# Stage counts of the routing generator in the steady-state loop of a two-layer graph-attention and top-2 mixture-of-experts kernel

A Trainium2 kernel in Tile, reviewed for correctness before it was run.

## The reference

~~~python
import numpy as np
import jax
import jax.numpy as jnp
def _softmax(x, axis=-1):
    return jax.nn.softmax(x, axis=axis)
def _gelu(x):
    return jax.nn.gelu(x, approximate=True)
def _silu(x):
    return jax.nn.silu(x)
def _sigmoid(x):
    return jax.nn.sigmoid(x)
def _layernorm(x, axis=-1, eps=1e-5):
    m = jnp.mean(x, axis=axis, keepdims=True)
    v = jnp.var(x, axis=axis, keepdims=True)
    return (x - m) / jnp.sqrt(v + eps)
def _scatter_add(tgt, idx, src, axis=0):
    return tgt.at[idx].add(src)
def _segment_sum(src, seg, n):
    return jax.ops.segment_sum(src, seg, n)
kernel_name = 'mk_adj_ffn_d2_adj_256_032f1b'
def setup_inputs(seed: int = 0):
    np.random.seed(seed)
    _w = jnp.asarray
    def _rec_inputs():
        import jax
        import jax.numpy as jnp
        _gk = jax.random.key(seed)
        x = -0.0002928 + 1 * jax.random.normal(jax.random.fold_in(_gk, 1), (128, 64, 256), jnp.float32)
        _w = (1.0 + jnp.arange(64, dtype=jnp.float32)) ** -0.5
        _w = _w / _w.mean()
        _pij = jnp.clip(0.125 * _w[:, None] * _w[None, :], 0.0, 1.0)
        _a = jax.random.uniform(jax.random.fold_in(_gk, 2), (128, 64, 64)) < _pij
        adj = _a.astype(jnp.int32)
        return x, adj
    x, adj = _rec_inputs()
    def _L0_gnn_setup():
        import jax, jax.numpy as jnp
        import numpy as np
        NEG_BIG = -9000000000000000.0
        key = jax.random.key(seed)
        k_h, k_adj, k_W, k_a = jax.random.split(key, 4)
        B, N, F_in, F_out = (8, 2048, 256, 256)
        h = jax.random.normal(k_h, (B, N, F_in), dtype=jnp.float32)
        adj = jax.random.randint(k_adj, (B, N, N), 0, 2, dtype=jnp.int32)
        gain = 1.414
        lim_W = gain * np.sqrt(6.0 / (F_in + F_out))
        W = jax.random.uniform(k_W, (F_in, F_out), dtype=jnp.float32, minval=-lim_W, maxval=lim_W)
        lim_a = gain * np.sqrt(6.0 / (2 * F_out + 1))
        a = jax.random.uniform(k_a, (2 * F_out, 1), dtype=jnp.float32, minval=-lim_a, maxval=lim_a)
        return {'h': h, 'adj': adj, 'W': W, 'a': a}
    _L0_gnn_all = _L0_gnn_setup()
    _L0_gnn_in = {k: v for k, v in _L0_gnn_all.items() if k in ('W', 'a', )}
    del _L0_gnn_all
    def _L0_ffn_setup():
        import jax, jax.numpy as jnp
        import numpy as np
        NUM_EXPERTS = 8
        TOP_K = 2
        B, S, D = (8, 8192, 256)
        def _moe(tokens, router_w, w1, b1, w2, b2):
            N = tokens.shape[0]
            E = router_w.shape[0]
            logits = tokens.astype(jnp.float32) @ router_w.astype(jnp.float32).T
            probs = jax.nn.softmax(logits, axis=-1)
            rw, re = jax.lax.top_k(probs, TOP_K)
            if TOP_K > 1:
                rw = rw / jnp.maximum(rw.sum(-1, keepdims=True), 1e-12)
            rw = rw.astype(tokens.dtype)
            combine = jnp.zeros((N, E), tokens.dtype).at[jnp.arange(N)[:, None], re].set(rw)
            out = tokens
            for e in range(E):
                h = jax.nn.gelu(tokens @ w1[e] + b1[e], approximate=False)
                y = h @ w2[e] + b2[e]
                out = out + combine[:, e:e + 1] * y
            return out
        key = jax.random.key(seed)
        ks = jax.random.split(key, 4)
        scale = 1.0 / np.sqrt(D).astype(np.float32)
        return {'input_embeddings': jax.random.normal(ks[0], (B, S, D), jnp.float32), 'router_w': jax.random.normal(ks[1], (NUM_EXPERTS, D), jnp.float32) * scale, 'w1': jax.random.normal(ks[2], (NUM_EXPERTS, D, D), jnp.float32) * scale, 'b1': jnp.zeros((NUM_EXPERTS, D), jnp.float32), 'w2': jax.random.normal(ks[3], (NUM_EXPERTS, D, D), jnp.float32) * scale, 'b2': jnp.zeros((NUM_EXPERTS, D), jnp.float32)}
    _L0_ffn_all = _L0_ffn_setup()
    _L0_ffn_in = {k: v for k, v in _L0_ffn_all.items() if k in ('router_w', 'w1', 'b1', 'w2', 'b2', )}
    del _L0_ffn_all
    def _L1_gnn_setup():
        import jax, jax.numpy as jnp
        import numpy as np
        ALPHA = 0.2
        NEG_BIG = -9000000000000000.0
        key = jax.random.key(seed)
        k1, k2, k3, k4 = jax.random.split(key, 4)
        B, N, F_in, F_out = (8, 2048, 256, 256)
        x = jax.random.normal(k1, (B, N, F_in), dtype=jnp.float32)
        adj = jax.random.randint(k2, (B, N, N), 0, 2, dtype=jnp.int32)
        limW = float(np.sqrt(6.0 / (F_in + F_out)))
        W = jax.random.uniform(k3, (F_in, F_out), minval=-limW, maxval=limW, dtype=jnp.float32)
        lima = float(np.sqrt(6.0 / (2 * F_out + 1)))
        a = jax.random.uniform(k4, (2 * F_out, 1), minval=-lima, maxval=lima, dtype=jnp.float32)
        return {'x': x, 'adj': adj, 'W': W, 'a': a}
    _L1_gnn_all = _L1_gnn_setup()
    _L1_gnn_in = {k: v for k, v in _L1_gnn_all.items() if k in ('W', 'a', )}
    del _L1_gnn_all
    def _L1_ffn_setup():
        import jax, jax.numpy as jnp
        import numpy as np
        D_MODEL = 256
        EXPERT_DIM = 512
        NUM_EXPERTS = 8
        TOP_K = 2
        SEQ_LEN = 2048
        BATCH = 2
        key = jax.random.key(seed)
        ks = jax.random.split(key, 8)
        s = 0.02
        x = jax.random.normal(ks[0], (SEQ_LEN, BATCH, D_MODEL), dtype=jnp.float32)
        Wg = jax.random.normal(ks[1], (D_MODEL, NUM_EXPERTS), dtype=jnp.float32) * s
        bg = jax.random.normal(ks[2], (NUM_EXPERTS,), dtype=jnp.float32) * s
        bias = jnp.zeros((NUM_EXPERTS,), dtype=jnp.float32)
        W1 = jax.random.normal(ks[3], (NUM_EXPERTS, D_MODEL, EXPERT_DIM), dtype=jnp.float32) * s
        b1 = jax.random.normal(ks[4], (NUM_EXPERTS, EXPERT_DIM), dtype=jnp.float32) * s
        W2 = jax.random.normal(ks[5], (NUM_EXPERTS, EXPERT_DIM, D_MODEL), dtype=jnp.float32) * s
        b2 = jax.random.normal(ks[6], (NUM_EXPERTS, D_MODEL), dtype=jnp.float32) * s
        return {'x': x, 'Wg': Wg, 'bg': bg, 'bias': bias, 'W1': W1, 'b1': b1, 'W2': W2, 'b2': b2}
    _L1_ffn_all = _L1_ffn_setup()
    _L1_ffn_in = {k: v for k, v in _L1_ffn_all.items() if k in ('Wg', 'bg', 'bias', 'W1', 'b1', 'W2', 'b2', )}
    del _L1_ffn_all
    return {
        "x": x,
        "adj": adj,
        "L0_gnn_W": _L0_gnn_in["W"],
        "L0_gnn_a": _L0_gnn_in["a"],
        "L0_ffn_router_w": _L0_ffn_in["router_w"],
        "L0_ffn_w1": _L0_ffn_in["w1"],
        "L0_ffn_b1": _L0_ffn_in["b1"],
        "L0_ffn_w2": _L0_ffn_in["w2"],
        "L0_ffn_b2": _L0_ffn_in["b2"],
        "L1_gnn_W": _L1_gnn_in["W"],
        "L1_gnn_a": _L1_gnn_in["a"],
        "L1_ffn_Wg": _L1_ffn_in["Wg"],
        "L1_ffn_bg": _L1_ffn_in["bg"],
        "L1_ffn_bias": _L1_ffn_in["bias"],
        "L1_ffn_W1": _L1_ffn_in["W1"],
        "L1_ffn_b1": _L1_ffn_in["b1"],
        "L1_ffn_W2": _L1_ffn_in["W2"],
        "L1_ffn_b2": _L1_ffn_in["b2"],
    }
def reference(x, adj, L0_gnn_W, L0_gnn_a, L0_ffn_router_w, L0_ffn_w1, L0_ffn_b1, L0_ffn_w2, L0_ffn_b2, L1_gnn_W, L1_gnn_a, L1_ffn_Wg, L1_ffn_bg, L1_ffn_bias, L1_ffn_W1, L1_ffn_b1, L1_ffn_W2, L1_ffn_b2):
    import jax
    import jax.numpy as jnp
    def _L0_gnn_ref(h, adj, W, a):
        import jax, jax.numpy as jnp
        import numpy as np
        NEG_BIG = -9000000000000000.0
        F_out = W.shape[1]
        Wh = jnp.matmul(h, W)
        a1 = a[:F_out, 0]
        a2 = a[F_out:, 0]
        e = (Wh @ a1)[:, :, None] + (Wh @ a2)[:, None, :]
        masked = jnp.where(adj > 0, e, jnp.float32(NEG_BIG))
        attention = jax.nn.softmax(masked, axis=-1)
        h_prime = jnp.matmul(attention, Wh)
        return jax.nn.elu(h_prime)
    def _L0_ffn_ref(input_embeddings, router_w, w1, b1, w2, b2):
        import jax, jax.numpy as jnp
        import numpy as np
        NUM_EXPERTS = 8
        TOP_K = 2
        B, S, D = (8, 8192, 256)
        def _moe(tokens, router_w, w1, b1, w2, b2):
            N = tokens.shape[0]
            E = router_w.shape[0]
            logits = tokens.astype(jnp.float32) @ router_w.astype(jnp.float32).T
            probs = jax.nn.softmax(logits, axis=-1)
            rw, re = jax.lax.top_k(probs, TOP_K)
            if TOP_K > 1:
                rw = rw / jnp.maximum(rw.sum(-1, keepdims=True), 1e-12)
            rw = rw.astype(tokens.dtype)
            combine = jnp.zeros((N, E), tokens.dtype).at[jnp.arange(N)[:, None], re].set(rw)
            out = tokens
            for e in range(E):
                h = jax.nn.gelu(tokens @ w1[e] + b1[e], approximate=False)
                y = h @ w2[e] + b2[e]
                out = out + combine[:, e:e + 1] * y
            return out
        b, s, d = input_embeddings.shape
        tokens = input_embeddings.reshape(b * s, d)
        return _moe(tokens, router_w, w1, b1, w2, b2).reshape(b, s, d)
    def _L1_gnn_ref(x, adj, W, a):
        import jax, jax.numpy as jnp
        import numpy as np
        ALPHA = 0.2
        NEG_BIG = -9000000000000000.0
        F_out = W.shape[1]
        Wh = jnp.einsum('bnf,fo->bno', x, W)
        a1, a2 = (a[:F_out, 0], a[F_out:, 0])
        e = (Wh @ a1)[:, :, None] + (Wh @ a2)[:, None, :]
        e = jnp.where(e > 0, e, ALPHA * e)
        attention = jnp.where(adj > 0, e, NEG_BIG)
        attention = jax.nn.softmax(attention, axis=-1)
        h_prime = jnp.einsum('bij,bjo->bio', attention, Wh)
        return jax.nn.elu(h_prime)
    def _L1_ffn_ref(x, Wg, bg, bias, W1, b1, W2, b2):
        import jax, jax.numpy as jnp
        import numpy as np
        D_MODEL = 256
        EXPERT_DIM = 512
        NUM_EXPERTS = 8
        TOP_K = 2
        SEQ_LEN = 2048
        BATCH = 2
        x_flat = x.reshape(-1, D_MODEL)
        gate_logits = x_flat @ Wg + bg + bias
        topk_vals, topk_idx = jax.lax.top_k(gate_logits, TOP_K)
        topk_w = jax.nn.softmax(topk_vals, axis=-1)
        combine = (jax.nn.one_hot(topk_idx, NUM_EXPERTS, dtype=x.dtype) * topk_w[..., None]).sum(axis=1)
        h = jax.nn.relu(jnp.einsum('td,edh->teh', x_flat, W1) + b1)
        y = jnp.einsum('teh,ehd->ted', h, W2) + b2
        out = jnp.einsum('ted,te->td', y, combine)
        return out.reshape(x.shape)
    x = x + _L0_gnn_ref(_layernorm(x, axis=-1), adj, L0_gnn_W, L0_gnn_a)
    x = x + _L0_ffn_ref(_layernorm(x, axis=-1), L0_ffn_router_w, L0_ffn_w1, L0_ffn_b1, L0_ffn_w2, L0_ffn_b2)
    x = x + _L1_gnn_ref(_layernorm(x, axis=-1), adj, L1_gnn_W, L1_gnn_a)
    x = x + _L1_ffn_ref(_layernorm(x, axis=-1), L1_ffn_Wg, L1_ffn_bg, L1_ffn_bias, L1_ffn_W1, L1_ffn_b1, L1_ffn_W2, L1_ffn_b2)
    return x
_drawn_inputs = setup_inputs
def setup_inputs(seed=0):
    import zlib
    import numpy as np
    out = dict(_drawn_inputs(seed))
    spreads = {'L0_ffn_b1': (0.0, 0.377), 'L0_ffn_b2': (0.0, 0.1), 'L1_ffn_bias': (0.0, 0.63)}
    factors = {'L1_ffn_bg': 8.0, 'L1_ffn_b1': 33.008, 'L1_ffn_b2': 8.0}
    for name, (base, spread) in spreads.items():
        noise = np.random.default_rng([zlib.crc32(name.encode()), seed]).standard_normal(out[name].shape)
        drawn = base * np.exp(spread * noise) if base else spread * noise
        out[name] = jnp.asarray(drawn.astype(out[name].dtype))
    for name, factor in factors.items():
        out[name] = (out[name] * factor).astype(out[name].dtype)
    return out
~~~

## The kernel before

This version produced NaN or inf:

~~~text
NonfiniteError: res0 has 34048 nan elements, 12.98828125%
~~~

~~~python
from contextlib import ExitStack
import concourse.bass as bass
import concourse.tile as tile
from concourse import mybir
from concourse.masks import make_identity, make_upper_triangular
from concourse._compat import with_exitstack
F32 = mybir.dt.float32
I32 = mybir.dt.int32
AF = mybir.ActivationFunctionType
ALU = mybir.AluOpType
AX = mybir.AxisListType
SP = mybir.EngineType.SP
ORDERED = {SP, mybir.EngineType.PE, mybir.EngineType.DVE, mybir.EngineType.Activation}
P = 128
NG = 64
D = 256
KD = D // P
E = 8
TT = 4
TB = TT * P
NEG_BIG = 9000000000000000.0
LN_EPS = 1e-5
ALPHA = 0.2
SL = 256
ST = SL // P
ROW = [D + 2, D + 4]
META = D
@with_exitstack
def adj_ffn_kernel(
    ctx: ExitStack,
    tc: tile.TileContext,
    x: bass.AP,
    adj: bass.AP,
    gnn_w: list,
    gnn_a: list,
    router: list,
    w1: list,
    b1: list,
    w2: list,
    b2: list,
    bg: bass.AP,
    gbias: bass.AP,
    out: bass.AP,
):
    nc = tc.nc
    N = x.shape[0]
    NT = N // P
    NB = N // TB
    CUT = NB // 2 + 1
    CAP = N + 2 * SL
    SB = 2 * TB // SL
    FIRST = 3
    LAG = 2
    SF = SB * LAG + E - 1
    KS = (2 * LAG + 2) * SB // 2
    HC = [w.shape[2] // P for w in w1]
    O2 = [KD * h * P for h in HC]
    OB2 = [o + h * D for o, h in zip(O2, HC)]
    OB1 = [o + D for o in OB2]
    WC = [o + h for o, h in zip(OB1, HC)]
    const = ctx.enter_context(tc.tile_pool(name="const", bufs=1))
    work = ctx.enter_context(tc.tile_pool(name="work", bufs=3))
    small = ctx.enter_context(tc.tile_pool(name="small", bufs=2))
    slot = ctx.enter_context(tc.tile_pool(name="slot", bufs=2))
    ps_c = ctx.enter_context(tc.tile_pool(name="ps_c", bufs=2, space=bass.MemoryType.PSUM))
    ps_s = ctx.enter_context(tc.tile_pool(name="ps_s", bufs=1, space=bass.MemoryType.PSUM))
    x_t = x.rearrange("(b t p) d -> b p t d", t=TT, p=P)
    adj_t = adj.rearrange("(b t p) j -> b p t j", t=TT, p=P)
    out_t = out.rearrange("(b t p) d -> b p t d", t=TT, p=P)
    def dram(name, shape):
        return nc.dram_tensor(name, shape, F32, kind="Internal").ap()
    lists = [dram(f"lists{l}", (E * CAP + E * SL, ROW[l])) for l in range(2)]
    bcat = [dram(f"bcat{l}", (E, P, D + HC[l])) for l in range(2)]
    mid = dram("mid", (N, D))
    res = [dram(f"res{i}", (2 * N, D)) for i in range(2)]
    mid_t = mid.rearrange("(b t p) d -> b p t d", t=TT, p=P)
    res_t = [r.rearrange("(b t p k) d -> b p t (k d)", t=TT, p=P, k=2) for r in res]
    sums_t = [mid_t, out_t]
    def part(b):
        return int(b >= CUT)
    ctx.enter_context(tc.manual_schedule(engines=ORDERED))
    ident = const.tile([P, P], F32, name="ident")
    make_identity(nc, ident)
    imod = const.tile([P, NG], F32, name="imod")
    nc.gpsimd.tensor_tensor(imod, ident[:, 0:NG], ident[:, NG : 2 * NG], ALU.add)
    same = const.tile([P, P], F32, name="same")
    nc.gpsimd.memset(same, 0.0)
    for g in range(2):
        r = slice(g * NG, (g + 1) * NG)
        nc.gpsimd.memset(same[r, r], 1.0)
    nhalf = const.tile([P, TT], F32, name="nhalf")
    nc.gpsimd.memset(nhalf, -0.5)
    before = const.tile([P, P], F32, name="before")
    make_upper_triangular(nc, before, 1.0, diag=False)
    ones = const.tile([P, P], F32, name="ones")
    nc.gpsimd.memset(ones, 1.0)
    order = const.tile([P, E], F32, name="order")
    eidx = const.tile([P, E + 1], F32, name="eidx")
    start = const.tile([P, E], F32, name="start")
    upto = const.tile([P, E, E], F32, name="upto")
    nc.gpsimd.memset(upto, 0.0)
    for e in range(E):
        nc.gpsimd.memset(order[:, e : e + 1], float(E - e))
        nc.gpsimd.memset(eidx[:, e : e + 1], float(e))
        nc.gpsimd.memset(start[:, e : e + 1], float(e * CAP))
        nc.gpsimd.memset(upto[:, e, 0 : e + 1], 1.0)
    nc.gpsimd.memset(eidx[:, E : E + 1], float(E))
    pad = const.tile([P, ST, ROW[1]], F32, name="pad")
    nc.gpsimd.memset(pad, 0.0)
    nc.gpsimd.memset(pad[:, :, META : META + 1], float(2 * N))
    nc.gpsimd.memset(pad[:, :, META + 1 : META + 2], -1.0)
    pT_bd = [const.tile([P, TT, P], F32, name=f"pT_bd{i}") for i in range(3)]
    for t in pT_bd:
        nc.gpsimd.memset(t, 0.0)
    gw, av = [], []
    def load_gw(l):
        gw.append(const.tile([P, KD, D + 2], F32, name=f"gw{l}"))
        av.append(const.tile([P, KD, 2], F32, name=f"av{l}"))
        nc.sync.dma_start(
            out=gw[l][:, :, 0:D], in_=gnn_w[l].rearrange("(k p) f -> p k f", p=P)
        )
        nc.sync.dma_start(out=av[l], in_=gnn_a[l])
    def make_gw(l):
        wt = work.tile([P, KD, D], F32, tag="xt", name=f"wt{l}", bufs=2)
        for o in range(KD):
            pt = ps_c.tile([P, D], F32, tag="a", name=f"pwt{l}_{o}")
            for k in range(KD):
                nc.tensor.transpose(
                    pt[:, k * P : (k + 1) * P], gw[l][:, k, o * P : (o + 1) * P], ident
                )
            nc.scalar.copy(wt[:, o, :], pt)
        for k in range(KD):
            pa = ps_c.tile([P, 2], F32, tag="a", name=f"pa{l}_{k}")
            for o in range(KD):
                nc.tensor.matmul(
                    pa,
                    lhsT=wt[:, o, k * P : (k + 1) * P],
                    rhs=av[l][:, o, :],
                    start=(o == 0),
                    stop=(o == KD - 1),
                )
            nc.scalar.copy(gw[l][:, k, D : D + 2], pa)
    rw = [const.tile([P, KD, E], F32, name=f"rw{l}") for l in range(2)]
    gb2 = const.tile([P, 2, E], F32, name="gb2")
    def load_router():
        for l in range(2):
            nc.sync.dma_start(out=rw[l], in_=router[l].rearrange("(k p) e -> p k e", p=P))
        nc.sync.dma_start(out=gb2[:, 0, :], in_=bg.partition_broadcast(P))
        nc.sync.dma_start(out=gb2[:, 1, :], in_=gbias.partition_broadcast(P))
    def counted(name, shape, pattern, base, mult):
        ti = work.tile(shape, I32, tag="cap", name=f"{name}_i")
        nc.gpsimd.iota(ti, pattern=pattern, base=base, channel_multiplier=mult)
        t = const.tile(shape, F32, name=name)
        nc.vector.tensor_copy(t, ti)
        return t
    def gather_biases(l):
        tb = work.tile([P, E, D + HC[l]], F32, tag="yb", name=f"tb{l}", bufs=2)
        nc.sync.dma_start(
            out=tb[:, :, 0:D],
            in_=b2[l].rearrange("e d -> (e d)").partition_broadcast(P).rearrange(
                "p (e d) -> p e d", e=E
            ),
        )
        nc.sync.dma_start(out=tb[:, :, D : D + HC[l]], in_=b1[l])
        if l == 0:
            nc.vector.tensor_scalar(tb[:, :, 0:D], tb[:, :, 0:D], -2.0, None, ALU.add)
        return tb
    def put_biases(l, tb):
        nc.sync.dma_start(out=bcat[l].rearrange("e p d -> p e d"), in_=tb)
    def ln_stats(xb, name):
        st = small.tile([P, TT, 6], F32, tag="st", name=f"st_{name}")
        mv = small.tile([P, TT, 2], F32, tag="mv", name=f"mv_{name}", bufs=4)
        for t in range(TT):
            nc.vector.bn_stats(st[:, t, :], xb[:, t, :])
            nc.vector.bn_aggr(mv[:, t, :], st[:, t, :])
            if t == 1:
                yield
        ve = small.tile([P, TT], F32, tag="ve", name=f"ve_{name}")
        nc.vector.tensor_scalar(ve, mv[:, :, 1], LN_EPS, None, ALU.add)
        rs = small.tile([P, TT], F32, tag="rs", name=f"rs_{name}", bufs=4)
        nc.gpsimd.tensor_tensor(rs, ve, nhalf, ALU.pow)
        return mv, rs
    def ln_apply(xb, stats, outs, name):
        mv, rs = stats
        nb = small.tile([P, TT], F32, tag="nb", name=f"nb_{name}", bufs=4)
        nc.vector.scalar_tensor_tensor(nb, mv[:, :, 0], -1.0, rs, ALU.mult, ALU.mult)
        for t in range(TT):
            nc.scalar.activation(
                outs(t), xb[:, t, :], AF.Identity, bias=nb[:, t : t + 1], scale=rs[:, t : t + 1]
            )
        return nb
    def transposed(src, tag, ptag, name, both):
        xt = work.tile([P, KD, TB], F32, tag=tag, name=f"xt_{name}", bufs=2)
        for k in range(KD):
            pt = ps_c.tile([P, TB], F32, tag=ptag, name=f"pt_{name}_{k}")
            for t in range(TT):
                nc.tensor.transpose(
                    pt[:, t * P : (t + 1) * P], src[:, t, k * P : (k + 1) * P], ident
                )
            if k % 2 == 0 and not both:
                nc.vector.tensor_copy(xt[:, k, :], pt)
            else:
                nc.scalar.copy(xt[:, k, :], pt)
        return xt
    def attend(l, b, blk):
        name = f"g{l}_{b}"
        xs, yb, ai = blk["in"]
        for t in range(TT):
            for k in range(2 * l):
                nc.vector.scalar_tensor_tensor(
                    xs[:, t, :],
                    yb[:, t, k * D : (k + 1) * D],
                    cs[:, b * TT + t, k : k + 1],
                    xs[:, t, :],
                    ALU.mult,
                    ALU.add,
                )
            yield
        stats = yield from ln_stats(xs, name)
        m = work.tile([P, TT, NG], F32, tag="cap", name=f"cap_{name}")
        nc.gpsimd.tensor_scalar(m, ai, 0.0, -NEG_BIG, ALU.is_le, ALU.mult)
        yield
        xn = work.tile([P, TT, D], F32, tag="xn", name=f"xn_{name}", bufs=2)
        ln_apply(xs, stats, lambda t: xn[:, t, :], name)
        yield
        xt = transposed(xn, "xt", "a", name, l == 0)
        yield
        wh = work.tile([P, TT, D + 2], F32, tag="wh", name=f"wh_{name}")
        for t in range(TT):
            pw = ps_c.tile([P, D + 2], F32, tag="a", name=f"pw_{name}_{t}")
            for k in range(KD):
                nc.tensor.matmul(
                    pw,
                    lhsT=xt[:, k, t * P : (t + 1) * P],
                    rhs=gw[l][:, k, :],
                    start=(k == 0),
                    stop=(k == KD - 1),
                )
            nc.scalar.copy(wh[:, t, :], pw)
        yield
        sm2 = work.tile([P, TT, NG], F32, tag="sm2", name=f"sm2_{name}")
        nc.vector.tensor_tensor(
            sm2,
            imod.unsqueeze(1).to_broadcast([P, TT, NG]),
            wh[:, :, D + 1 : D + 2].to_broadcast([P, TT, NG]),
            ALU.mult,
        )
        yield
        pe = ps_c.tile([P, TT, NG], F32, tag="a", name=f"pe_{name}")
        nc.tensor.matmul(pe, lhsT=same, rhs=sm2, start=True, stop=False)
        nc.tensor.matmul(
            pe,
            lhsT=ident,
            rhs=wh[:, :, D : D + 1].to_broadcast([P, TT, NG]),
            start=False,
            stop=True,
        )
        ee = work.tile([P, TT, NG], F32, tag="ee", name=f"ee_{name}")
        if l == 1:
            nc.scalar.copy(ee, pe)
            nc.vector.scalar_tensor_tensor(ee, ee, ALPHA, ee, ALU.mult, ALU.max)
            nc.vector.tensor_tensor(ee, ee, m, ALU.add)
        else:
            nc.vector.tensor_tensor(ee, pe, m, ALU.add)
        mx = small.tile([P, TT], F32, tag="emx", name=f"emx_{name}")
        nc.vector.tensor_reduce(mx, ee, AX.X, ALU.max, negate=True)
        sm = small.tile([P, TT], F32, tag="esm", name=f"esm_{name}")
        for t in range(TT):
            nc.scalar.activation(
                ee[:, t, :], ee[:, t, :], AF.Exp, bias=mx[:, t : t + 1],
                accum_out=sm[:, t : t + 1],
            )
        yield
        rc = small.tile([P, TT], F32, tag="erc", name=f"erc_{name}")
        nc.vector.reciprocal(rc, sm)
        nc.vector.tensor_tensor(ee, ee, rc.unsqueeze(2).to_broadcast([P, TT, NG]), ALU.mult)
        yield
        pp = ps_c.tile([NG, TT, P], F32, tag="a", name=f"pp_{name}")
        for t in range(TT):
            nc.tensor.transpose(pp[:, t, :], ee[:, t, :], ident)
        pT = pT_bd[(NB * l + b) % 3]
        nc.vector.tensor_copy(pT[0:NG, :, 0:NG], pp[:, :, 0:NG])
        nc.scalar.copy(pT[NG:P, :, NG:P], pp[:, :, NG:P])
        yield
        po, ex = [], []
        for h in range(TT // 2):
            po.append(ps_c.tile([P, 2, D], F32, tag="a", name=f"po_{name}_{h}"))
            for j in range(2):
                nc.tensor.matmul(
                    po[h][:, j, :],
                    lhsT=pT[:, 2 * h + j, :],
                    rhs=wh[:, 2 * h + j, 0:D],
                    start=True,
                    stop=True,
                )
            ex.append(work.tile([P, 2, D], F32, tag="ex", name=f"ex_{name}_{h}"))
            nc.scalar.activation(ex[h], po[h], AF.Exp)
        yield
        xb = work.tile([P, TT, D], F32, tag="xb", name=f"xb_{name}")
        blk["xb"] = xb
        rs = [slice(2 * h, 2 * h + 2) for h in range(TT // 2)]
        for h, r in enumerate(rs):
            nc.vector.scalar_tensor_tensor(xb[:, r, :], po[h], 0.0, xs[:, r, :], ALU.max, ALU.add)
        yield
        for h, r in enumerate(rs):
            nc.vector.scalar_tensor_tensor(
                xb[:, r, :], ex[h], 1.0, xb[:, r, :], ALU.min, ALU.add
            )
    def largest(lg, name):
        mx = small.tile([P, TT], F32, tag="mx", name=f"mx_{name}", bufs=4)
        nc.vector.tensor_reduce(mx, lg, AX.X, ALU.max)
        eq = small.tile([P, TT, E], F32, tag="eq", name=f"eq_{name}")
        nc.vector.tensor_tensor(
            eq, lg, mx.unsqueeze(2).to_broadcast([P, TT, E]), ALU.is_equal
        )
        nc.vector.tensor_tensor(
            eq, eq, order.unsqueeze(1).to_broadcast([P, TT, E]), ALU.mult
        )
        mo = small.tile([P, TT], F32, tag="mo", name=f"mo_{name}", bufs=4)
        nc.vector.tensor_reduce(mo, eq, AX.X, ALU.max)
        oh = small.tile([P, TT, E], F32, tag="oh", name=f"oh_{name}", bufs=4)
        nc.vector.tensor_tensor(
            oh, eq, mo.unsqueeze(2).to_broadcast([P, TT, E]), ALU.is_equal
        )
        return mx, mo, oh
    cs = const.tile([P, NT, 2], F32, name="cs")
    base = [start, start]
    done = [None, None]
    written = [[], []]
    filled = [[], []]
    summed = []
    def unordered(group, ins, keep=()):
        tc.declare_no_dep(
            ins.ins, group=group, keep=[i.ins for i in keep], reason="different rows"
        )
        tc.add_to_no_dep_group(group, ins.ins)
    def route(l, b, blk):
        name = f"r{l}_{b}"
        xb = blk["xb"]
        stats = yield from ln_stats(xb, name)
        yield
        tn = work.tile([P, TT, ROW[1]], F32, tag="tn", name=f"tn_{name}")
        nb = ln_apply(xb, stats, lambda t: tn[:, t, 0:D], name)
        if l == 0:
            rs1 = small.tile([P, TT], F32, tag="rs1", name=f"rs1_{name}")
            nc.vector.tensor_scalar(rs1, stats[1], 1.0, None, ALU.add)
        yield
        tT = transposed(tn, "tT", "r", name, l == 0)
        yield
        pl = ps_c.tile([P, TT, E], F32, tag="r", name=f"pl_{name}")
        for t in range(TT):
            for k in range(KD):
                nc.tensor.matmul(
                    pl[:, t, :],
                    lhsT=tT[:, k, t * P : (t + 1) * P],
                    rhs=rw[l][:, k, :],
                    start=(k == 0),
                    stop=(k == KD - 1),
                )
        lg = small.tile([P, TT, E], F32, tag="lg", name=f"lg_{name}")
        if l == 0:
            nc.vector.tensor_copy(lg, pl)
        else:
            nc.vector.tensor_tensor(lg, pl, gb2[:, 0:1, :].to_broadcast([P, TT, E]), ALU.add)
            nc.vector.tensor_tensor(lg, lg, gb2[:, 1:2, :].to_broadcast([P, TT, E]), ALU.add)
        m1, o1, oh1 = largest(lg, f"{name}a")
        if l == 0:
            for t in range(TT):
                nc.scalar.activation(
                    xb[:, t, :], xb[:, t, :], AF.Identity, bias=nb[:, t : t + 1],
                    scale=rs1[:, t : t + 1],
                )
        ins = nc.gpsimd.dma_start(out=sums_t[l][b], in_=xb)
        if l == 1:
            unordered("sums", ins)
            summed.append(ins)
        yield
        l2 = small.tile([P, TT, E], F32, tag="l2", name=f"l2_{name}")
        nc.vector.scalar_tensor_tensor(l2, oh1, -1e30, lg, ALU.mult, ALU.add)
        m2, o2, oh2 = largest(l2, f"{name}b")
        mm = small.tile([P, TT, E], F32, tag="mm", name=f"mm_{name}")
        nc.vector.tensor_tensor(mm, oh1, oh2, ALU.add)
        q = small.tile([P, TT], F32, tag="q", name=f"q_{name}")
        nc.vector.tensor_tensor(q, m2, m1, ALU.subtract)
        yield
        nc.scalar.activation(q, q, AF.Exp)
        yield
        r = slice(b * TT, (b + 1) * TT)
        c1 = small.tile([P, TT], F32, tag="c1", name=f"c1_{name}")
        nc.vector.tensor_scalar(c1, q, 1.0, None, ALU.add)
        nc.vector.tensor_scalar(
            tn[:, :, META + 1 : META + 2], o1.unsqueeze(2), -1.0, float(E), ALU.mult, ALU.add
        )
        if l == 0:
            nc.vector.tensor_copy(tn[:, :, META : META + 1], token2[:, r].unsqueeze(2))
            w1st, w2nd, less = cs[:, r, 0:1], cs[:, r, 1:2], 0.0
        else:
            nc.vector.tensor_copy(tn[:, :, META : META + 1], token[:, r].unsqueeze(2))
            w1st, w2nd, less = tn[:, :, META + 2 : META + 3], tn[:, :, META + 3 : META + 4], 1.0
        nc.vector.reciprocal(w1st, c1.unsqueeze(2))
        nc.vector.scalar_tensor_tensor(
            w2nd, q.unsqueeze(2), less, w1st, ALU.subtract, ALU.mult
        )
        yield
        pn = ps_c.tile([P, 2, TT * E], F32, tag="r", name=f"pn_{name}")
        mf = mm.rearrange("p t e -> p (t e)")
        nc.tensor.matmul(pn[:, 0, :], lhsT=before, rhs=mf, start=True, stop=True)
        nc.tensor.matmul(pn[:, 1, :], lhsT=ones, rhs=mf, start=True, stop=True)
        at = small.tile([P, TT + 1, E], F32, tag="at", name=f"at_{name}", bufs=3)
        nc.vector.tensor_copy(at[:, 0, :], base[l])
        for t in range(TT):
            nc.vector.tensor_tensor(
                at[:, t + 1, :], at[:, t, :], pn[:, 1, t * E : (t + 1) * E], ALU.add
            )
        base[l] = at[:, TT, :]
        ps = small.tile([P, TT, E], F32, tag="ps", name=f"ps_{name}")
        nc.vector.tensor_tensor(
            ps, pn[:, 0, :].rearrange("p (t e) -> p t e", e=E), at[:, 0:TT, :], ALU.add
        )
        pos = small.tile([P, 2, TT], F32, tag="pos", name=f"pos_{name}")
        for k, oh in enumerate((oh1, oh2)):
            nc.vector.tensor_tensor(oh, oh, ps, ALU.mult)
            nc.vector.tensor_reduce(pos[:, k, :], oh, AX.X, ALU.add)
        ix = small.tile([P, 2, TT], I32, tag="ix", name=f"ix_{name}")
        nc.vector.tensor_copy(ix, pos)
        yield
        wr = []
        for t in range(TT):
            for k in range(2):
                ins = nc.gpsimd.indirect_dma_start(
                    out=lists[l],
                    out_offset=bass.IndirectOffsetOnAxis(ap=ix[:, k, t : t + 1], axis=0),
                    in_=tn[:, t, 0 : ROW[l]],
                    in_offset=None,
                )
                unordered(f"lists{l}", ins, keep=filled[l])
                wr.append(ins)
        written[l].append(wr)
        yield
        if b - (CUT if b >= CUT and l == 0 else 0) >= LAG:
            slots.take(l, b, SB, (yield from plan(l, f"p{l}_{b}", SB, False)))
            yield
        if b == NB - 1 or (l == 0 and b == CUT - 1):
            fill_up(l, b)
            slots.take(l, b, SF, (yield from plan(l, f"p{l}_{b}r", SF, True)), True)
    def fill_up(l, b):
        bi = small.tile([P, E], I32, tag="bi", name=f"bi{l}_{b}")
        nc.vector.tensor_copy(bi, base[l])
        wr = []
        for e in range(E):
            r = nc.values_load(
                bi[0:1, e : e + 1], engines=[SP], min_val=0, max_val=E * CAP - SL,
                skip_runtime_bounds_check_because="a list ends within its room",
            )
            ins = nc.sync.dma_start(
                out=lists[l][bass.ds(r, SL), :].rearrange("(t p) d -> p t d", p=P),
                in_=pad[:, :, 0 : ROW[l]],
            )
            unordered(f"lists{l}", ins)
            wr.append(ins)
        written[l].append(wr)
        filled[l].extend(wr)
    def plan(l, name, n, last):
        if done[l] is None:
            du = small.tile([P, E + 1], F32, tag="du", name=f"du_{name}", bufs=3)
            nc.vector.tensor_scalar(du, eidx, float(CAP // SL), None, ALU.mult)
            done[l] = du
        lf = small.tile([P, E], F32, tag="lf", name=f"lf_{name}")
        nc.vector.scalar_tensor_tensor(lf, done[l][:, 0:E], -float(SL), base[l], ALU.mult, ALU.add)
        gt = small.tile([P, E, KS], F32, tag="gt", name=f"gt_{name}")
        if not last:
            nc.vector.tensor_scalar(lf, lf, float(SL - 1), None, ALU.subtract)
        nc.vector.tensor_tensor(
            gt,
            lf.unsqueeze(2).to_broadcast([P, E, KS]),
            steps.unsqueeze(1).to_broadcast([P, E, KS]),
            ALU.is_gt,
        )
        ns = small.tile([P, E], F32, tag="ns", name=f"ns_{name}")
        nc.vector.tensor_reduce(ns, gt, AX.X, ALU.add)
        cu = small.tile([P, E, E], F32, tag="cu", name=f"cu_{name}")
        nc.vector.tensor_tensor(cu, upto, ns.unsqueeze(1).to_broadcast([P, E, E]), ALU.mult)
        cum = small.tile([P, E], F32, tag="cum", name=f"cum_{name}")
        nc.vector.tensor_reduce(cum, cu, AX.X, ALU.add)
        yield
        ge = small.tile([P, SF, E + 1], F32, tag="ge", name=f"ge_{name}")
        nc.vector.tensor_tensor(
            ge[:, 0:n, 0:E],
            cum.unsqueeze(1).to_broadcast([P, n, E]),
            snum[:, 0:n].unsqueeze(2).to_broadcast([P, n, E]),
            ALU.is_le,
        )
        es = small.tile([P, SF], F32, tag="es", name=f"es_{name}", bufs=5)
        nc.vector.tensor_reduce(es[:, 0:n], ge[:, 0:n, 0:E], AX.X, ALU.add)
        pv = small.tile([P, E + 1], F32, tag="pv", name=f"pv_{name}")
        nc.vector.tensor_tensor(pv[:, 0:E], cum, ns, ALU.subtract)
        nc.vector.tensor_scalar(pv[:, E : E + 1], eidx[:, 0:1], float(SB * LAG), None, ALU.add)
        w = small.tile([P, E + 1], F32, tag="w", name=f"w_{name}")
        nc.vector.tensor_tensor(w, done[l], pv, ALU.subtract)
        yield
        nc.vector.tensor_tensor(
            ge[:, 0:n, :],
            eidx.unsqueeze(1).to_broadcast([P, n, E + 1]),
            es[:, 0:n].unsqueeze(2).to_broadcast([P, n, E + 1]),
            ALU.is_equal,
        )
        nc.vector.tensor_tensor(
            ge[:, 0:n, :], ge[:, 0:n, :], w.unsqueeze(1).to_broadcast([P, n, E + 1]), ALU.mult
        )
        us = small.tile([P, SF], F32, tag="us", name=f"us_{name}")
        nc.vector.tensor_reduce(us[:, 0:n], ge[:, 0:n, :], AX.X, ALU.add)
        tab = small.tile([P, 2, SF], I32, tag="tab", name=f"tab_{name}", bufs=5)
        nc.vector.tensor_tensor(tab[:, 0, 0:n], us[:, 0:n], snum[:, 0:n], ALU.add)
        nc.vector.tensor_scalar(tab[:, 1, 0:n], es[:, 0:n], float(E - 1), None, ALU.min)
        if last:
            tk = ns
        else:
            tk = small.tile([P, E], F32, tag="tk", name=f"tk_{name}")
            nc.vector.tensor_scalar(tk, pv[:, 0:E], -1.0, float(n), ALU.mult, ALU.add)
            nc.vector.scalar_tensor_tensor(tk, tk, 0.0, ns, ALU.max, ALU.min)
        du = small.tile([P, E + 1], F32, tag="du", name=f"du2_{name}", bufs=3)
        nc.vector.tensor_copy(du[:, E : E + 1], done[l][:, E : E + 1])
        nc.vector.tensor_tensor(du[:, 0:E], done[l][:, 0:E], tk, ALU.add)
        done[l] = du
        if last:
            at = small.tile([P, E], F32, tag="bu", name=f"bu_{name}")
            nc.vector.tensor_scalar(at, du[:, 0:E], float(SL), None, ALU.mult)
            base[l] = at
        return es, tab, sum(written[l], [])
    def fetch(l, name, s, tab, filled):
        u = nc.values_load(
            tab[0:1, 0, s : s + 1], engines=[SP], min_val=0, max_val=(E * CAP + E * SL) // SL - 1,
            skip_runtime_bounds_check_because="the plan's units are within the lists",
        )
        xg = slot.tile([P, ST, ROW[1]], F32, tag="xg", name=f"xg_{name}", bufs=8)
        ins = nc.sync.dma_start(
            out=xg[:, :, 0 : ROW[l]],
            in_=lists[l][bass.ds(u * SL, SL), :].rearrange("(t p) d -> p t d", p=P),
        )
        unordered(f"lists{l}", ins, keep=filled)
        return xg
    class Slots:
        def __init__(self):
            self.all = []
            self.nf = self.nw = self.nx = self.nh = self.ny = 0
            self.limit = 0
            self.ready = None
            self.last = []
        def take(self, l, b, n, plan, rest=False):
            es, tab, ins = plan
            for s in range(n):
                self.all.append(
                    {"l": l, "s": s, "es": es, "tab": tab, "filled": ins,
                     "part": part(b), "sums": list(summed), "rest": rest}
                )
        def fetch(self):
            self.limit = self.nf
            while self.nf < min(len(self.all), self.ny + 8):
                sl = self.all[self.nf]
                sl["xg"] = fetch(sl["l"], f"s{self.nf}", sl["s"], sl["tab"], sl["filled"])
                self.nf += 1
        def weights(self):
            k = self.nw
            self.nw += 1
            sl = self.all[k]
            l = sl["l"]
            e = nc.values_load(
                sl["tab"][0:1, 1, sl["s"] : sl["s"] + 1], engines=[SP], min_val=0, max_val=E - 1,
                skip_runtime_bounds_check_because="the plan's experts are below E",
            )
            wc = slot.tile([P, WC[l]], F32, tag="wc", name=f"wc_s{k}", bufs=4)
            nc.sync.dma_start(
                out=wc[:, 0 : O2[l]].rearrange("p (k f) -> p k f", k=KD),
                in_=w1[l][bass.ds(e, 1), :, :].rearrange("o (k p) f -> p (o k) f", p=P),
            )
            nc.sync.dma_start(
                out=wc[:, O2[l] : OB2[l]].rearrange("p (k f) -> p k f", k=HC[l]),
                in_=w2[l][bass.ds(e, 1), :, :].rearrange("o (k p) f -> p (o k) f", p=P),
            )
            nc.sync.dma_start(
                out=wc[:, OB2[l] : WC[l]],
                in_=bcat[l][bass.ds(e, 1), :, :].rearrange("o p f -> (o p) f"),
            )
            sl["wc"] = wc
        def ahead(self):
            while self.nw < min(self.ny + 4, len(self.all)):
                self.weights()
        def x(self):
            k = self.nx
            if k == min(self.limit, self.nf) or k > self.nh:
                return
            self.nx += 1
            sl = self.all[k]
            self.ahead()
            xg = sl["xg"]
            px = ps_s.tile([P, KD, SL], F32, tag="px", name=f"px_s{k}")
            for c in range(KD):
                for t in range(ST):
                    nc.tensor.transpose(
                        px[:, c, t * P : (t + 1) * P], xg[:, t, c * P : (c + 1) * P], ident
                    )
            xT = slot.tile([P, KD, SL], F32, tag="xT", name=f"xT_s{k}")
            nc.vector.tensor_copy(xT, px)
            to = slot.tile([P, ST], I32, tag="to", name=f"to_s{k}", bufs=8)
            other = xg[:, :, META + 1], sl["es"][:, sl["s"] : sl["s"] + 1]
            if sl["l"] == 0:
                nc.vector.scalar_tensor_tensor(
                    to, *other, xg[:, :, META], ALU.not_equal, ALU.add
                )
            else:
                if sl["rest"]:
                    free = slot.tile([P, ST], F32, tag="free", name=f"free_s{k}")
                    nc.vector.tensor_tensor(free, xg[:, :, META], place, ALU.subtract)
                    le = slot.tile([P, ST, SL], F32, tag="le", name=f"le_s{k}", bufs=1)
                    for t in range(ST):
                        nc.vector.tensor_scalar(
                            le[:, t, :], places, free[:, t : t + 1], None, ALU.is_ge
                        )
                    sl["le"] = le
                else:
                    nc.vector.tensor_copy(to, xg[:, :, META])
                cf = slot.tile([P, ST], F32, tag="cf", name=f"cf_s{k}", bufs=6)
                nc.vector.scalar_tensor_tensor(
                    cf, *other, xg[:, :, META + 3], ALU.not_equal, ALU.mult
                )
                nc.vector.tensor_tensor(cf, cf, xg[:, :, META + 2], ALU.add)
                sl["cf"] = cf
            sl["xT"], sl["to"] = xT, to
        def spare(self, k):
            sl = self.all[k]
            at = sl["xg"][:, :, META]
            le = sl["le"]
            pu = ps_c.tile([P, ST], F32, tag="r", name=f"pu_s{k}")
            for u in range(ST):
                for t in range(ST):
                    nc.tensor.matmul(
                        pu[:, u : u + 1],
                        lhsT=le[:, t, u * P : (u + 1) * P],
                        rhs=ones[:, 0:1],
                        start=(t == 0),
                        stop=(t == ST - 1),
                    )
            ix = slot.tile([P, ST], F32, tag="ix", name=f"ix_s{k}")
            nc.vector.scalar_tensor_tensor(ix, place, -2.0 * N, pu, ALU.add, ALU.add)
            nc.vector.scalar_tensor_tensor(ix, at, 2.0 * N, ix, ALU.is_equal, ALU.mult)
            nc.vector.tensor_tensor(sl["to"], ix, at, ALU.add)
        def h(self):
            k = self.nh
            self.weighted()
            if k == self.nx or k == self.ny + 2:
                return
            self.nh += 1
            sl = self.all[k]
            l = sl["l"]
            wc, xT = sl["wc"], sl["xT"]
            hT = slot.tile([P, HC[l], SL], F32, tag="hT", name=f"hT_s{k}")
            for f in range(0, HC[l], 2):
                ph = ps_s.tile([P, 2, SL], F32, tag="ph", name=f"ph_s{k}_{f}", bufs=2)
                for j in range(2):
                    for c in range(KD):
                        o = c * HC[l] * P + (f + j) * P
                        nc.tensor.matmul(
                            ph[:, j, :],
                            lhsT=wc[:, o : o + P],
                            rhs=xT[:, c, :],
                            start=(c == 0),
                            stop=(c == KD - 1),
                        )
                for j in range(2):
                    nc.scalar.activation(
                        hT[:, f + j, :], ph[:, j, :], AF.Gelu if l == 0 else AF.Relu,
                        bias=wc[:, OB1[l] + f + j : OB1[l] + f + j + 1],
                    )
            sl["hT"] = hT
            if l == 1 and sl["rest"]:
                self.spare(k)
        def y(self, last=False):
            k = self.ny
            self.weighted()
            if k >= self.nh - (not last):
                return
            self.ny += 1
            sl = self.all[k]
            l = sl["l"]
            wc, hT = sl["wc"], sl["hT"]
            py = ps_s.tile([P, ST, D], F32, tag="py", name=f"py_s{k}")
            for t in range(ST):
                for f in range(HC[l]):
                    nc.tensor.matmul(
                        py[:, t, :],
                        lhsT=hT[:, f, t * P : (t + 1) * P],
                        rhs=wc[:, O2[l] + f * D : O2[l] + (f + 1) * D],
                        start=(f == 0),
                        stop=(f == HC[l] - 1),
                    )
            ys = slot.tile([P, ST, D], F32, tag="ys", name=f"ys_s{k}", bufs=4)
            nc.vector.tensor_tensor(
                ys, py, wc[:, OB2[l] : OB1[l]].unsqueeze(1).to_broadcast([P, ST, D]), ALU.add
            )
            sl["ys"] = ys
            for t in range(ST):
                if l == 0:
                    ins = nc.gpsimd.indirect_dma_start(
                        out=res[sl["part"]],
                        out_offset=self.row(sl, t),
                        in_=ys[:, t, :],
                        in_offset=None,
                        bounds_check=2 * N - 1,
                        oob_is_err=False,
                    )
                    unordered(f"res{sl['part']}", ins)
            if l == 1:
                self.ready = k
            self.ahead()
        def row(self, sl, t):
            return bass.IndirectOffsetOnAxis(ap=sl["to"][:, t : t + 1], axis=0)
        def weighted(self):
            k = self.ready
            if k is None:
                return
            self.ready = None
            sl = self.all[k]
            ys, cf = sl["ys"], sl["cf"]
            now = []
            for t in range(ST):
                nc.scalar.activation(
                    ys[:, t, :], ys[:, t, :], AF.Identity, scale=cf[:, t : t + 1]
                )
                ins = nc.gpsimd.indirect_dma_start(
                    out=out,
                    out_offset=self.row(sl, t),
                    in_=ys[:, t, :],
                    in_offset=None,
                    compute_op=ALU.add,
                )
                unordered("sums", ins, keep=self.last + sl["sums"])
                now.append(ins)
            self.last = now
    def load_block(l, b, first=None):
        xs = work.tile([P, TT, D], F32, tag="xs", name=f"xs{l}_{b}")
        yb = None
        nc.sync.dma_start(out=xs, in_=(mid_t if l else x_t)[b])
        if first:
            first()
        if l:
            yb = work.tile([P, TT, 2 * D], F32, tag="yb", name=f"yb{l}_{b}", bufs=2)
            nc.sync.dma_start(out=yb, in_=res_t[part(b)][b])
        ai = work.tile([P, TT, NG], I32, tag="adj", name=f"adj{l}_{b}")
        nc.sync.dma_start(out=ai, in_=adj_t[b])
        return xs, yb, ai
    def rest_of_lists(l):
        for e in range(E):
            r = E * CAP + e * SL
            nc.sync.dma_start(
                out=lists[l][r : r + SL, :].rearrange("(t p) d -> p t d", p=P),
                in_=pad[:, :, 0 : ROW[l]],
            )
    slots = Slots()
    blks = [{"l": l, "b": b} for l in range(2) for b in range(NB)]
    def there(i):
        return 0 <= i < len(blks) and blks[i]
    def load(i, first=None):
        if there(i):
            k = blks[i]
            if k["l"]:
                assert all(s["l"] or s["part"] != part(k["b"]) for s in slots.all[slots.ny :])
            k["in"] = load_block(k["l"], k["b"], first)
            k["a"] = attend(k["l"], k["b"], k)
    def a(i, n=1):
        if there(i):
            for _ in range(n):
                next(blks[i]["a"], None)
    def r(i, n=1):
        if there(i):
            k = blks[i]
            if "r" not in k:
                k["r"] = route(k["l"], k["b"], k)
            for _ in range(n):
                next(k["r"], None)
    h, y, x = slots.h, slots.y, slots.x
    load(0, lambda: load_gw(0))
    load(1)
    load(2)
    load_router()
    a(0, 6)
    make_gw(0)
    a(0)
    a(1, 6)
    token2 = counted("token2", [P, NT], [[2 * P, NT]], 0, 2)
    token = counted("token", [P, NT], [[P, NT]], 0, 1)
    place = counted("place", [P, ST], [[P, ST]], 0, 1)
    att = lambda b: [(a, b, 4), (a, b, 2)] + [(a, b)] * 7 + [(a, b, 2), (a, b)]
    chains = [
        (0, att(0)[3:] + [(r, 0, 2)] + [(r, 0)] * 8),
        (1, att(1)[2:] + [(r, 1, 2)] + [(r, 1)] * 8),
        (2, att(2) + [(r, 2, 2)] + [(r, 2)] * 8 + [(r, 2, 3)]),
        (11, att(FIRST) + [(r, FIRST, 2)]),
        (20, att(FIRST + 1)[:3]),
    ]
    turn = 0
    while any(c for _, c in chains):
        for first, chain in chains:
            if turn >= first and chain:
                stage, *what = chain.pop(0)
                stage(*what)
        if turn == 2:
            places = counted("places", [P, SL], [[1, SL]], 0, 0)
            steps = counted("steps", [P, KS], [[SL, KS]], 0, 0)
            snum = counted("snum", [P, SF], [[1, SF]], 0, 0)
            tb0 = gather_biases(0)
        if turn == 5:
            put_biases(0, tb0)
            load_gw(1)
        if turn in (6, 8, 11):
            load(FIRST + (turn - 6) // 2)
        if turn == 11:
            make_gw(1)
        turn += 1
    slots.fetch()
    for t in range(FIRST, len(blks)):
        n = t + 1
        more = len(slots.all) - slots.ny > SB + 1
        join = t + 2 == NB
        if t + 3 != NB:
            load(t + 3)
        if t == FIRST:
            put_biases(1, gather_biases(1))
            rest_of_lists(0)
        if t == FIRST + 1:
            rest_of_lists(1)
        a(n)
        h()
        x()
        r(t)
        r(t - 1)
        a(n)
        r(t)
        if not join:
            a(t + 2)
        y()
        r(t - 1)
        a(n)
        h()
        x()
        r(t - 1)
        slots.fetch()
        r(t)
        a(n)
        if not join:
            a(t + 2, 2)
        y()
        h()
        x()
        a(n)
        r(t)
        r(t)
        a(t + 2, 4 if join else 1)
        y()
        a(n)
        a(t + 2, 1 + join)
        if more:
            h()
            x()
            r(t - 1)
            y()
        r(t - 1, 2)
        slots.fetch()
        h()
        x()
        a(t + 2)
        a(n)
        a(n)
        r(t)
        r(t)
        r(t)
        y()
        a(n)
        r(n, 2)
        if t + 3 == NB:
            y(True)
            load(t + 3)
    r(len(blks) - 1, 6)
    slots.fetch()
    while slots.nx < len(slots.all):
        h()
        x()
        y()
        slots.fetch()
    while slots.ny < len(slots.all):
        h()
        y(True)
    slots.weighted()
def kernel(**inputs):
    import numpy as _np
    import concourse.bacc as _bacc
    from concourse.bass_utils import run_bass_kernel_spmd as _run
    a = {n: _np.ascontiguousarray(v) for n, v in inputs.items()}
    def laid(v):
        return _np.ascontiguousarray(v)
    def scores(v):
        return laid(v.reshape(2, KD, P).transpose(2, 1, 0))
    def hidden(v):
        return laid(v.reshape(E, -1, P).transpose(2, 0, 1))
    nc = _bacc.Bacc("TRN2", target_bir_lowering=False, num_devices=1)
    arrays = {}
    def given(name, v):
        arrays[f"in_{name}_dram"] = v
        return nc.dram_tensor(
            f"in_{name}_dram", v.shape, mybir.dt.from_np(v.dtype), kind="ExternalInput"
        ).ap()
    n, g, d = a["x"].shape
    args = [
        given("x", a["x"].reshape(n * g, d)),
        given("adj", a["adj"].reshape(n * g, g)),
        [given(f"gnn_w{l}", a[f"L{l}_gnn_W"]) for l in range(2)],
        [given(f"gnn_a{l}", scores(a[f"L{l}_gnn_a"])) for l in range(2)],
        [given("router0", laid(a["L0_ffn_router_w"].T)), given("router1", a["L1_ffn_Wg"])],
        [given("w1_0", a["L0_ffn_w1"]), given("w1_1", a["L1_ffn_W1"])],
        [given("b1_0", hidden(a["L0_ffn_b1"])), given("b1_1", hidden(a["L1_ffn_b1"]))],
        [given("w2_0", a["L0_ffn_w2"]), given("w2_1", a["L1_ffn_W2"])],
        [given("b2_0", a["L0_ffn_b2"]), given("b2_1", a["L1_ffn_b2"])],
        given("bg", a["L1_ffn_bg"]),
        given("bias", a["L1_ffn_bias"]),
    ]
    out = nc.dram_tensor("out_dram", (n * g, d), F32, kind="ExternalOutput").ap()
    with tile.TileContext(nc) as tc:
        adj_ffn_kernel(tc, *args, out)
    r = _run(nc, [arrays], core_ids=[0])
    return r.results[0]["out_dram"].reshape(n, g, d)
~~~

## The change

The kernel interleaves three streams per trip: attention of coming blocks (`a`), routing of the current and previous block (`r`), and expert slots (`h`, `x`, `y`). Each stream is a Python generator or counter advanced a fixed number of stages per trip. The edit gives the previous block's routing one more stage late in each trip. The closing plan of a list section is then always reached and its slots are taken before the next block's rows are placed.

~~~diff
--- before.py
+++ after.py
@@ -862,9 +862,9 @@
             h()
             x()
             r(t - 1)
             y()
-        r(t - 1, 2)
+        r(t - 1, 3)
         slots.fetch()
         h()
         x()
         a(t + 2)
~~~

## The check

The check is the build for the chip, then a run in the instruction-level simulator with its race detector on. The run must end, and the outputs must be finite and agree with the reference within bounds. The ways it can end:

A. it passes
B. a data race: two accesses to the same memory (SBUF, PSUM or DRAM) that nothing orders, a PSUM bank conflict among them
C. a semaphore race: a wait that different increments can meet, or an increment or clear that is not ordered with a wait and can change what the wait sees
D. deadlock or hang: instructions wait on each other for ever, whether the build finds the cycle, the simulator stops, or the run times out
E. NaN or inf turns up in an output or on the way
F. wrong values: finite, but they differ from the reference by more than the check allows
G. a read of memory that was never written or still holds another tile's data, or an access out of bounds
H. the build refuses the kernel: no space, an operand or instruction that the hardware rules do not allow, or a check of the builder such as low-precision accumulation
I. the chip stops the program with an error

## The review, before the run

**Routing stages, the edited place.** `route` has 10 yields up to the list scatters and 13 with a plan. A block that closes a section runs `fill_up` and a second plan, so it needs 16 calls.
- Block i gets 2 calls from `r(n, 2)` and 8 as `r(t)`. As `r(t - 1)` it then got 5, or 6 with `more`.
- `more` tests `len(slots.all) - slots.ny > SB + 1`, that is > 5. Counting the slots gives `len(all)` = 24 and `ny` = 19 at the start of trip 9, so `more` is false.
- Block 8 therefore stopped at 15 calls and its last `slots.take(... True)` never ran. That fits the old failure: 34048 NaN / 256 = 133 rows in a `[128, 4, 512]` read of `res0`, about one expert's share of a block.
- It now gets 16 calls. Call 16 also resets `base[l]` before block 9's ninth call places rows. Extra calls on finished generators are harmless.

**Slot counts after the edit.**
- Trip 9 ends with 43 slots, all in part 0, and `ny` = 23.
- Trips 10 to 13 retire five each, and `y(True)` adds one, so `ny` = 44 when `load(16)` runs. Its assert needs 43 and holds.
- Block 15's rest brings the count to 78. `ny` reaches 78 by the end of trip 20, before `load(25)` in trip 22. That assert holds too.
- Block 31 gets 2 + 8 + 6 = 16 calls.

**Buffers.**
- `xg` has 8 buffers, and `fetch` stops at `ny + 8`, so a reused slot has already been retired.
- `es` and `tab` have 5 buffers. Plan p+5 is written after plan p's slots are consumed, including the 15-slot rests.
- `wc` has 4 buffers against `ny + 4`.

**Lists.**
- Rests need at most 15 units (2048 rows plus 8 × 255), and `SF` = 15.
- Spare slots start at s ≥ 8, so their units lie in 272..278, which `rest_of_lists` fills.
- Scatters after a fill keep their edge through `keep=filled[l]`. In layer 0 pad rows give row 2N or above, and `bounds_check=2 * N - 1` drops them.

**Attention stages, the least trusted place.** `attend` yields:
- 4 times in the `TT` loop and once inside `ln_stats` (`if t == 1: yield`);
- after the mask, `ln_apply`, `transposed`, `wh`, `sm2`, exp, `rc`, `pp`, `po`/`ex`, and the first `xb` pass.

That is 15 yields, so the closing loop with `ex[h], 1.0, xb[:, r, :], ALU.min, ALU.add` runs only on call 16.

Calls given:
- Blocks 0 to 3 get 16 from the preamble and `att` (4+2+7+2+1).
- Block 4 gets 7 from `att(FIRST + 1)[:3]` and 9 from `a(n)`, so 16.
- Block 16 gets 4 + 2 + 1 = 7 in the `join` trip and 9 more, so 16.
- Every other block gets `a(t + 2)` = 1, `a(t + 2, 2)` = 2, `a(t + 2, 4 if join else 1)` = 1, `a(t + 2, 1 + join)` = 1 and `a(t + 2)` = 1, so 6. The nine `a(n)` calls make 15.

Blocks 5 to 15 and 17 to 31 therefore never run the last pass. No later trip calls `a` on them, and `next(..., None)` stays silent about unfinished generators. `r(n, 2)` then normalises an `xb` holding x + max(po, 0), without min(exp(po), 1).

The lost term is +1 where po > 0 and exp(po) elsewhere. The -2 added to layer 0's `b2` in `gather_biases` cancels exactly one +1 per layer. Rows of blocks 5 to 15 are off by about -2 in the output, and blocks 1 to 4 by about -1. The negative ELU branch is wrong as well, which also disturbs routing. Only block 0 has both layers complete. Everything stays finite, so the earlier run hit NaN before any comparison could show this.

**Numerics otherwise.** The mask, the softmax with the negated maximum and the combine weights match the reference.

Chances: A 8%, B 4%, C 1%, D 2%, E 3%, F 78%, G 2%, H 2%, I 0%.
Forecast: F.

## The result

The version gave wrong values.

~~~text
output 0 (128, 64, 256): relative error 6.032e-01 (under 2e-2 is asked for); farthest at (78, 47, 126): -4.6636738777160645 for -0.027163878083229065
~~~

## The repair

A later version passed the same check. Against the failing version:

~~~diff
--- before.py
+++ after.py
@@ -836,7 +836,7 @@
         a(n)
         r(t)
         if not join:
-            a(t + 2)
+            a(t + 2, 2)
         y()
         r(t - 1)
         a(n)
@@ -854,10 +854,10 @@
         a(n)
         r(t)
         r(t)
-        a(t + 2, 4 if join else 1)
+        a(t + 2, 5 if join else 1)
         y()
         a(n)
-        a(t + 2, 1 + join)
+        a(t + 2)
         if more:
             h()
             x()
~~~

## Which parts matter

Each of these was run through the same check:

- only the part of the repair at lines 839 to 839 (from `a(t + 2)`) of the failing version: passed the check
- only the part of the repair at lines 857 to 860 (from `a(t + 2, 4 if join else 1)`) of the failing version: gave wrong values, as before

## Why

The fault is a stage count that comes out one short. `attend` is a generator with 15 yields:
- four in its `TT` loop and one inside `ln_stats` at `if t == 1:`;
- one each after the mask, `ln_apply`, `transposed`, `wh`, `sm2`, the exp, `rc`, `pp`, and the `po`/`ex` pass;
- one after the first pass over `xb`.

Only a 16th call runs the closing loop, `nc.vector.scalar_tensor_tensor(xb[:, r, :], ex[h], 1.0, xb[:, r, :], ALU.min, ALU.add)` as laid over its lines.

In the steady loop a block is first named by `a(t + 2)` in one trip and then by `a(n)` in the next. The nine `a(n)` calls give nine stages. With `join` false, the lines `a(t + 2)`, `a(t + 2, 2)`, `a(t + 2, 4 if join else 1)`, `a(t + 2, 1 + join)` and the later `a(t + 2)` give 1 + 2 + 1 + 1 + 1 = 6. The total is 15. In the join trip, the one with t + 2 = NB = 16, block 16 gets 4 + 2 + 1 = 7, so 16 in all. Block 4 gets 7 stages from the preamble and 9 from the loop. Blocks 0 to 3 get all 16 in the preamble.

Blocks 5 to 15 (layer 0) and 17 to 31 (layer 1) therefore never emit the last pass. The 15th call has already set `blk["xb"]`, and `next(blks[i]["a"], None)` says nothing about an unfinished generator. `r(n, 2)` then reads an `xb` that holds xs + max(po, 0) without min(exp(po), 1). Everything is finite.

The lost term lies between 0 and 1 per layer. The -2.0 put into layer 0's `b2` in `gather_biases` still removes the two ones that the full formula would add. The tool's farthest element (78, 47, 126) is row 78 × 64 + 47 = 5039, which is block 5039 // 512 = 9. That block misses the pass in both layers.

The repair's first part turns `a(t + 2)` into `a(t + 2, 2)` under `if not join:`. Ordinary blocks then get 7 + 9 = 16 calls, and the 16th is the last `a(n)`, just before `r(n, 2)`. Run alone, this part passed. It cures the fault, because the missing instructions are now emitted.

The second part changes 4 to 5 and `1 + join` to 1. The join trip still gives 5 + 1 + 1 = 7, and the other trips keep their counts. It moves one stage earlier and has nothing to do with the fault. Run alone, it gave wrong values as before.

The edit under review, `r(t - 1, 3)`, concerns routing and is not the cause. The short `attend` count was already there in the version with NaN, which stopped on a `NonfiniteError`.

The evidence does not settle the size of the error. The direct loss is at most 2 per element, while the farthest element is off by about 4.64. The rest plausibly comes from changed layer norms, routing and expert outputs, which no run separates.

## On a chip

Yes, it would do harm: by the code the instructions of the last pass are never emitted for these blocks, so a chip would compute the same incomplete ELU and return wrong finite numbers with nothing to report. This rests on the code alone; no run on a chip is shown.

## The review in hindsight

The review named the fault and the right letter. The deciding step was to count the yields of `attend` (15, hence 16 calls) and set that against the calls each block receives, kept apart by preamble, join trip and ordinary trip: "The nine `a(n)` calls make 15." It did this although the edit touched only the routing generator.

It also explained why the earlier run had not shown the fault, and it noted that `next(..., None)` hides an unfinished generator. The runs of the parts bear out the count: adding one stage to the ordinary trips is enough to pass.

One estimate was loose. "Rows of blocks 5 to 15 are off by about -2 in the output" describes the largest direct loss only, and the farthest element, in block 9, is off by about -4.64. The review did mention disturbed routing but put no size on it.

## What to carry to other kernels

Where Python generators are advanced by hand-placed step counts, compare each generator's yields plus one with the calls it receives, separately for the preamble, the ordinary trip and every special trip. A driver that uses `next(g, None)` will not complain when the final stage never runs, so, for a generator whose result is complete only at its end, as `attend`'s `xb` is, an assert that it is exhausted before that result is read would be worth adding (not run). When a fix removes a NaN, recheck the neighbouring schedules as well, since the NaN may have stopped the run before wrong values could be seen.
